# Gated cross-attention followed by a top-2 mixture-of-experts feed-forward layer

A Trainium2 kernel in raw Bass, and a series of changes to it. Each change is traced through the code, then its result is given.

The kernel runs gated cross-attention over 16 batches and then an eight-expert feed-forward over 8 blocks of 512 rows. `schedule()` makes one event list in which unit u is one key tile of one head group, and r is its position among the 52 units of a batch; every engine walks this list in order and acts on the events it has code for. TensorE makes score (S), maximum (MX) and value (PV) products and many small products in the shared PSUM bank `misc`, while ScalarE, VectorE and GpSimd take exponentials, row maxima, norms and splits, and the sync engine packs `kpack` and `qmask` by DMA. After the list TensorE, ScalarE and VectorE share a loop over 256 chunks q, and the last batch's remaining events are attached to values of q by `TAIL_AT`. Order between engines comes from counting semaphores: `read_out` names the read that frees `misc`, and ring counts such as `s_exp`, `s_red` and `s_f2` free the other slots.

## The inputs

The reference program's inputs, by name, type and shape:

~~~text
x: float32 [16, 256, 128]
ctx_1024: float32 [16, 1601, 128]
g_xattn: float32 [1]
g_ffn: float32 [1]
L0_xattn_Wq: float32 [16, 128, 8]
L0_xattn_Wk: float32 [16, 128, 8]
L0_xattn_Wv: float32 [16, 128, 8]
L0_xattn_Wo: float32 [128, 128]
L0_ffn_router_w: float32 [8, 128]
L0_ffn_w1: float32 [8, 512, 128]
L0_ffn_b1: float32 [8, 512]
L0_ffn_w2: float32 [8, 128, 512]
L0_ffn_b2: float32 [8, 128]
~~~

## The kernel

This version passes the check below. Parts that the changes do not touch are left out, as marked.

~~~python
import math
from contextlib import ExitStack
import concourse.bass as bass
import numpy as np
from concourse import mybir
F32 = mybir.dt.float32
F32R = mybir.dt.float32r
I32 = mybir.dt.int32
ALU = mybir.AluOpType
ACT = mybir.ActivationFunctionType
AX = mybir.AxisListType
B, N, D = 16, 256, 128
M = 1601
H, DH = 16, 8
NE, HID = 8, 512
P = 128
SCALE = 0.125
LN_EPS = 1e-5
TOPK_EPS = 1e-8
NT = N // P
TILES = B * NT
HG = 4
NG = H // HG
KT = -(-M // P)
UNITS = NG * KT
WIN = 402
WSTART = [0, 400, 800, M - WIN]
NW = len(WSTART)
KCH = [(0, 401), (401, 400), (801, 400), (1201, 400)]
VCH = [(0, 4), (4, 4), (8, 4), (12, 1)]
VC = DH + 1
VW = VC * (H - 1) + 32
PARTS = 3
MAXROW = PARTS * HG * DH
SCORE_ROWS = MAXROW + 2
LAG = 3
AHEAD = KT + 7
ST_BUFS = 3
MX_BUFS = 3
PT_BUFS = 8
BLK = 512
NBLK = B * N // BLK
BT = BLK // P
HC = HID // P
CHUNKS = NBLK * NE * HC
RING = 4
HP_BUFS = 3
HLAG = 3
CWB = 3
K_PART, Q_PART = (0, 1, 0), (0, 0, 1)
GUESS = float(0x5F3759DF)
NEWTON = 3
NEXT_AT = {0: ("N", "X"), 6: ("X",), 10: ("Q",), 14: ("K", 0), 16: ("K", 1), 18: ("K", 2),
           20: ("K", 3), 23: ("PK", 0), 24: ("PK", 1), 28: ("V", 0), 30: ("V", 1), 32: ("V", 2),
           34: ("V", 3), 36: ("PK", 2), 49: ("PK", 3)}
LAST_AT = {4: ("F1", 1), 8: ("F2",), 12: ("F3",), 14: ("N", "L"), 24: ("L",), 26: ("R",),
           29: ("E",)}
MOE_AT = {34: ("XS", 0), 36: ("W", 0), 39: ("W", 1), 42: ("W", 2), 45: ("W", 3)}
TAIL_AT = {1: ("F1", 1), 4: ("F2",), 6: ("F3",), 7: ("N", "L"), 14: ("L",), 16: ("R",), 18: ("E",)}
EARLY = sum(e[0] == "W" for e in MOE_AT.values())
HALF_AT, TURN_AT = 44, 9
def key_rows(kt):
    return min(P, M - kt * P)
def schedule():
    ev = []
    n_max = HG * NT * NW
    n_groups = B * NG
    def at_batch(e, b):
        return e + (b,) if e[0] == "N" else e[:1] + (b,) + e[1:]
    def last(v):
        return v % KT == KT - 1
    def maxima(v):
        windows = []
        for G, kt in (divmod(v, KT), divmod(v + 1, KT)):
            if G < n_groups:
                windows += [[("MX", G, m)] for m in range(kt * n_max // KT, (kt + 1) * n_max // KT)]
                if kt == KT - 1:
                    windows[-1].append(("MF", G))
        parts = [[] for _ in range(5)]
        for i, w in enumerate(windows):
            parts[i * 5 // len(windows)] += w
        return parts
    ev += [("N", "X", 0)] + [("K", 0, c) for c in range(len(KCH))] + [("X", 0), ("Q", 0)]
    ev += [("PK", 0, 0), ("PK", 0, 1)]
    ev += [("V", 0, c) for c in range(len(VCH))]
    for v in range(0, AHEAD, 2):
        ev += sum(maxima(v), [])
        if v == KT + 1:
            ev += [("MT", 0), ("PK", 0, 2), ("PK", 0, 3)]
    for u in range(B * UNITS):
        b, r = divmod(u, UNITS)
        G = u // KT
        if u % 2 == 0:
            parts = maxima(u + AHEAD)
        copy = [("PC", (u - LAG) // KT)] if u >= LAG and last(u - LAG) else []
        ev += copy * (u % 2) + [("S", u, 0)] + parts.pop(0)
        ev += [("S", u, 1)] + copy * (1 - u % 2) + parts.pop(0)
        if u % 2 and u >= LAG:
            ev += [("PV", v) for v in (u - LAG, u - LAG + 1) if v % 2 or not last(v)]
        elif u % 2 == 0 and u >= LAG and last(u - LAG + 1):
            ev.append(("PV", u - LAG + 1))
        if u % 2:
            ev += parts.pop(0)
        if u % KT == TURN_AT and G + 1 < n_groups:
            ev.append(("MT", G + 1))
        if b + 1 < B and r in NEXT_AT:
            ev.append(at_batch(NEXT_AT[r], b + 1))
        if b > 0 and r in LAST_AT:
            ev.append(at_batch(LAST_AT[r], b - 1))
        if r == HALF_AT:
            ev.append(("F1", b, 0))
        if b == B - 1 and r in MOE_AT:
            ev.append(MOE_AT[r])
    ev += [("PV", B * UNITS - n) for n in range(LAG - 1, 0, -1)] + [("PC", n_groups - 1)]
    return ev, {q: at_batch(e, B - 1) for q, e in TAIL_AT.items()}
def uses_shared_bank(e):
    return e[0] in ("X", "Q", "V", "MT", "F1", "F2", "F3", "L", "R") or e[0] == "K" and e[1] > 0
def build(nc, x, ctxT, gates, wq, wk, wv, woT, rwT, w1T, b1T, w2T, b2T, ident, ehots, out):
# ... lines 119 to 127 left out
    with ctx:
        def sb(name, shape, dt=F32):
            return ctx.enter_context(nc.sbuf_tensor(name, shape, dt))
        def sem(name):
            return ctx.enter_context(nc.semaphore(name))
        def carve(flat, sizes):
            at, parts = 0, []
            for n in sizes:
                parts.append(flat[:, at:at + n])
                at += n
            return parts
# ... lines 139 to 151 left out
        halves = kpack[:, :, :, :].rearrange("p a g m -> p a (g m)")
        def weights(n, ex):
            at = (ex % EARLY * 3 + n) * HID
            return halves[:, ex // EARLY, at:at + HID]
# ... lines 156 to 193 left out
        bank = [ctx.enter_context(nc.psum_tensor(f"bank{i}", [P, BLK], F32)) for i in range(8)]
# ... lines 195 to 214 left out
        s_klo = sem("s_klo")
        s_qd = [[sem(f"s_qd{i}{g}") for g in range(NG)] for i in range(2)]
        s_kd = [[sem(f"s_kd{i}{g}") for g in range(NG)] for i in range(2)]
        s_v = sem("s_v")
        s_mxp = sem("s_mxp")
# ... lines 220 to 222 left out
        s_mxd = [sem("s_mxd0"), sem("s_mxd1")]
        s_st = sem("s_st")
        s_exp = sem("s_exp")
        s_pv = sem("s_pv")
# ... lines 227 to 230 left out
        s_res = sem("s_res")
        s_x2T = sem("s_x2T")
        s_lgt = sem("s_lgt")
        s_lg = sem("s_lg")
        s_pe = sem("s_pe")
        s_cw = sem("s_cw")
        s_wh = sem("s_wh")
        s_wl = sem("s_wl")
        s_xh = sem("s_xh")
        s_xl = sem("s_xl")
        s_hp = sem("s_hp")
# ... lines 242 to 245 left out
        s_cwp = sem("s_cwp")
        s_cwT = sem("s_cwT")
        s_cbp = sem("s_cbp")
        s_cb = sem("s_cb")
        s_yt = sem("s_yt")
        s_acc = sem("s_acc")
        s_tp = sem("s_tp")
        s_o = sem("s_o")
        s_out = sem("s_out")
        signal = {"X": s_xnT, "Q": s_qlo, "K": s_klo, "V": s_v, "MT": s_mxT, "F1": s_conc,
                  "F2": s_concT, "F3": s_res, "L": s_x2T, "R": s_lgt}
        uses = dict.fromkeys(signal, 0)
        uses["K"] = len(KCH)
        read_out = []
        for e in misc_no:
            uses[e[0]] += 1
            read_out.append((signal[e[0]], uses[e[0]]))
        block = ctx.enter_context(nc.Block())
        def waiter(eng):
            seen = {}
            def wait(s, value):
                if value > seen.get(id(s), 0):
                    seen[id(s)] = value
                    eng.wait_ge(s, value)
            return wait
        @block.sync
        def _(eng):
# ... lines 273 to 280 left out
            for dst, src in ((wo_sb, woT), (rw_sb, rwT), (b1_sb, b1T), (b2_sb, b2T),
                             (gate, gates.partition_broadcast(P)), (ehot_f, ehots)):
                eng.dma_start(dst[:, :], src).then_inc(s_w2, 16)
            eng.dma_start(ctx_sb[:, 1, :], ctxT[1]).then_inc(s_ctx[1], 16)
            def load_expert(ex):
                for i, w in enumerate((w1T, w2T)):
                    eng.dma_start(wraw[:, ex % 2, i, :], w[:, ex * HID:(ex + 1) * HID]
                                  ).then_inc(s_wraw[ex % 2], 16)
            def load_after(ex):
                wait(s_wh, ex + 1)
                wait(s_wl, ex + 1)
                load_expert(ex + 2)
            for e in events:
                if e[0] == "PK":
                    b, g = e[1:]
                    wait(s_klo, len(KCH) * (b + 1))
                    wait(s_st, 2 * UNITS * (b - 1))
                    for part in range(PARTS):
                        r = part * HG * DH
                        eng.dma_start(kpack[r:r + HG * DH, b % 2, g, :].bitcast(F32),
                                      khl[g * HG * DH:(g + 1) * HG * DH, K_PART[part], :]
                                      .bitcast(F32)).then_inc(s_kd[b % 2][g], 16)
                    wait(s_fill, min(1 + b, 2))
                    wait(s_qlo, b + 1)
                    for part in range(PARTS):
                        r = part * HG * DH
                        for j in range(HG):
                            h, rj = g * HG + j, r + j * DH
                            eng.dma_start(qmask[rj:rj + DH, b % 2, g, j, :].bitcast(F32),
                                          qhl[h * DH:(h + 1) * DH, Q_PART[part], :]
                                          .bitcast(F32)).then_inc(s_qd[b % 2][g], 16)
                elif e[0] == "V" and e[2] == len(VCH) - 1:
                    b = e[1]
                    if b + 2 < B:
                        wait(s_v, len(VCH) * (b + 1))
                        eng.dma_start(ctx_sb[:, b % 2, :], ctxT[b + 2]).then_inc(s_ctx[b % 2], 16)
                    if b == 0:
                        load_expert(0)
                        load_expert(1)
                elif e[0] == "MT":
                    b, g = divmod(e[1], NG)
                    wait(s_mxT, e[1] + 1)
                    for half_no in range(2):
# ... lines 324 to 333 left out
            for k in range(NBLK):
                wait(s_o, k + 1)
                eng.dma_start(outs[:, k * BT:(k + 1) * BT, :],
                              x_sb[:, k * BT:(k + 1) * BT, :]).then_inc(s_out, 16)
            eng.wait_ge(s_out, 16 * NBLK)
        @block.gpsimd
        def _(eng):
            wait = waiter(eng)
            own = [0]
            def done(ins):
                ins.then_inc(s_pool, 1)
                own[0] += 1
                eng.wait_ge(s_pool, own[0])
            def zero_half(i):
                eng.memset(qmask[:, i, :, :, :].bitcast(F32), 0.0).then_inc(s_fill, 1)
                wait(s_fill, i + 1)
            zero_half(0)
            for e in all_events:
                if e[0] == "W":
                    wait(s_st, 2 * UNITS * (B - 1))
                    ex = e[1]
                    wait(s_wraw[ex % 2], 32 * (ex // 2 + 1))
                    eng.tensor_copy(weights(0, ex), wraw[:, ex % 2, 0, :])
                    eng.tensor_copy(weights(2, ex), wraw[:, ex % 2, 1, :]).then_inc(s_wh, 1)
                elif e[0] == "XS":
                    for g in range(NG):
                        wait(s_kd[(B - 1) % 2][g], 16 * PARTS * ((B - 1) // 2 + 1))
                    wait(s_x2T, BT // NT)
                    eng.tensor_copy(xh[:, 0, :], xn2T[:, 0:BLK]).then_inc(s_xh, 1)
                if e[0] != "N":
                    continue
                if e[1:] == ("X", 1):
                    zero_half(1)
                    eng.memset(kpack[MAXROW:P, :, :, :].bitcast(F32), 1.0).then_inc(s_fill, 1)
                    wait(s_fill, 3)
                _, which, b = e
                i = norm_no[which, b]
                wait(s_seed, i + 1)
                for _ in range(NEWTON):
                    done(eng.tensor_tensor(tmp[:, :], rstd[:, :], rstd[:, :], ALU.mult))
                    done(eng.tensor_tensor(tmp[:, :], tmp[:, :], var[:, :], ALU.mult))
                    done(eng.tensor_scalar(tmp[:, :], tmp[:, :], -0.5, 1.5, ALU.mult, ALU.add))
                    done(eng.tensor_tensor(rstd[:, :], rstd[:, :], tmp[:, :], ALU.mult))
                if i > 0:
                    wait(s_misc, misc_no[norms[i - 1]] + 1)
# ... lines 379 to 391 left out
        def _(eng):
            wait = waiter(eng)
            def misc_bank(e):
                if misc_no[e]:
                    wait(*read_out[misc_no[e] - 1])
            n_mx = 0
            wait(s_w, 16 * N_W)
            def attend(e):
                nonlocal n_mx
                kind = e[0]
                if kind == "S":
                    u, p = e[1:]
                    b, r = divmod(u, UNITS)
                    g, kt = divmod(r, KT)
                    G, c, n = b * NG + g, 2 * u + p, key_rows(kt)
                    wait(s_fill, 3)
                    wait(s_mxd[G % 2], 32 * (G // 2 + 1))
                    wait(s_exp, c - ST_BUFS + 1)
                    eng.matmul(st[c % ST_BUFS][0:n, :],
                               kpack[0:SCORE_ROWS, b % 2, g, kt * P:kt * P + n],
                               qmask[0:SCORE_ROWS, b % 2, g, 2 * p:2 * p + 2, :],
                               start=True, stop=True).then_inc(s_st, 1)
                elif kind == "MX":
                    G, m = e[1:]
# ... lines 416 to 418 left out
                    if m == 0:
                        wait(s_qd[b % 2][g], 16 * PARTS * HG * (b // 2 + 1))
                        wait(s_kd[b % 2][g], 16 * PARTS * (b // 2 + 1))
                    wait(s_red, n_mx - MX_BUFS + 1)
                    eng.matmul(mxp[n_mx % MX_BUFS][:, 0:WIN],
# ... lines 424 to 435 left out
                elif kind == "PV":
# ... lines 437 to 439 left out
                    n = key_rows(kt)
                    wait(s_v, len(VCH) * (b + 1))
                    wait(s_pvs, b * NG + g)
                    for j in range(HG):
                        if j % 2 == 0:
# ... lines 445 to 482 left out
                elif kind == "F1":
                    b, i = e[1:]
                    misc_bank(e)
                    wait(s_pvs, b * NG + 2 * i + 2)
                    for q in range(2 * NT):
                        at = q % NT * 2 + q // NT
# ... lines 489 to 499 left out
                elif kind == "R":
                    b = e[1]
                    misc_bank(e)
                    wait(s_x2T, b + 1)
                    for t in range(NT):
                        i = b * NT + t
# ... lines 506 to 508 left out
                elif kind == "F3":
                    misc_bank(e)
                    wait(s_concT, e[1] + 1)
                    wait(s_w2, 16 * N_W2)
                    for t in range(NT):
                        ins = eng.matmul(misc[:, t * P:(t + 1) * P], concT[:, t * P:(t + 1) * P],
                                         wo_sb[:, :], start=True, stop=True)
                    ins.then_inc(s_misc, 1)
            for e in events:
                attend(e)
            wait(s_exp, 2 * B * UNITS)
            wait(s_red, n_mx)
            wait(s_pvs, B * NG)
            def weight_rows(k):
                wait(s_cw, BT // NT * (k + 1))
                wait(s_o, k - 1)
                wait(s_cwT, k)
                for t in range(BT):
                    ins = eng.transpose(
                        turn[0:2 * NE, t * P:(t + 1) * P],
                        cwhl[:, k * BT + t, :, :].rearrange("p s e -> p (s e)").bitcast(F32),
                        id_sb[:, :])
                ins.then_inc(s_cwp, 1)
            def spread_weights(i):
                k, ex = divmod(i, NE)
                wait(s_cwT, k + 1)
                wait(s_cb, i)
                eng.matmul(spread[:, :], ehot[:, ex, :], cwT[0:2 * NE, k % 2, :],
                           start=True, stop=True).then_inc(s_cbp, 1)
            def turn_back(k):
                wait(s_acc, (NE - 1) * (k + 1))
                wait(s_cwT, min(k + 2, NBLK))
                for t in range(BT):
                    ins = eng.transpose(turn[:, t * P:(t + 1) * P],
                                        acc[:, k % 2, t * P:(t + 1) * P], id_sb[:, :])
                ins.then_inc(s_tp, 1)
            for q in range(CHUNKS + HLAG + 2 * HC):
                i, c = divmod(q, HC)
                if q < CHUNKS:
# ... lines 548 to 550 left out
                    if k == 0 and c == 0:
                        wait(s_wh, ex + 1)
                        wait(s_wl, ex + 1)
                    wait(s_xh, k + 1)
                    wait(s_xl, k + 1)
                    wait(s_hg, q - HP_BUFS + 1)
# ... lines 557 to 590 left out
        def _(eng):
            wait = waiter(eng)
            def packed(b):
                for g in range(NG):
                    wait(s_kd[b % 2][g], 16 * PARTS * (b // 2 + 1))
            def attend(e):
                kind = e[0]
                if kind == "S":
                    u, p = e[1:]
                    c, n = 2 * u + p, key_rows(u % KT)
                    wait(s_st, c + 1)
                    wait(s_pv, (c - PT_BUFS) // 2 + 1)
                    eng.activation(pt[0:n, c % PT_BUFS, :], st[c % ST_BUFS][0:n, :], ACT.Exp,
                                   scale=SCALE).then_inc(s_exp, 1)
                elif kind == "PC":
                    b, g = divmod(e[1], NG)
                    wait(s_pv, KT * (e[1] + 1))
                    if b > 0:
                        wait(s_misc, misc_no["F1", b - 1, g // 2] + 1)
                    cols = slice(g % 2 * N, (g % 2 + 1) * N)
                    eng.activation(pv_sb[:, g // 2, cols], pv[:, cols], ACT.Copy).then_inc(s_pvs, 1)
# ... lines 612 to 614 left out
                elif kind == "L":
                    wait(s_misc, misc_no[e] + 1)
                    eng.activation(xn2T[:, e[1] * N:(e[1] + 1) * N], misc[:, 0:N],
                                   ACT.Copy).then_inc(s_x2T, 1)
                elif kind == "Q":
                    b = e[1]
                    wait(s_misc, misc_no[e] + 1)
                    if b > 0:
                        for g in range(NG):
                            wait(s_qd[(b - 1) % 2][g], 16 * PARTS * HG * ((b - 1) // 2 + 1))
                    eng.activation(qhl[:, 0, :], misc[:, 0:N], ACT.Copy).then_inc(s_qhi, 1)
                elif kind == "K":
                    b, c = e[1:]
                    k0, kn = KCH[c]
                    if b > 0:
                        wait(s_misc, misc_no[e] + 1)
                        packed(b - 1)
                    else:
                        wait(s_k0, c + 1)
                    src = misc if b > 0 else bank[c]
                    eng.activation(khl[:, 0, k0:k0 + kn], src[:, 0:kn], ACT.Copy).then_inc(s_khi, 1)
                elif kind == "V":
# ... lines 637 to 639 left out
                    wait(s_misc, misc_no[e] + 1)
                    wait(s_pv, UNITS * (b - 1))
                    if b == 0:
                        wait(s_init, N_INIT)
# ... lines 644 to 648 left out
                elif kind == "MT":
                    G = e[1]
# ... lines 651 to 653 left out
                    eng.activation(mxT[:, :], misc[0:2 * HG, 0:N], ACT.Copy).then_inc(s_mxT, 1)
                elif kind == "F2":
                    wait(s_misc, misc_no[e] + 1)
                    eng.activation(concT[:, :], misc[:, 0:N], ACT.Copy).then_inc(s_concT, 1)
                elif kind == "N" and e[1:] == ("X", 1):
                    wait(s_w2, 16 * N_W2)
                    eng.activation(tgate[:, :], gate[:, :], ACT.Tanh).then_inc(s_tanh, 1)
                elif kind == "E":
                    b = e[1]
                    l_b = lg[:, b * NT:(b + 1) * NT, :]
                    wait(s_lg, b + 1)
                    eng.activation(l_b, l_b, ACT.Exp).then_inc(s_pe, 1)
            def split_block(k):
                wait(s_hp, HC * NE * (k - 1))
                eng.activation(xh[:, k % 2, :], xn2T[:, k * BLK:(k + 1) * BLK],
                               ACT.Copy).then_inc(s_xh, 1)
            def split_weights(ex):
                wait(s_wraw[ex % 2], 32 * (ex // 2 + 1))
                eng.activation(weights(0, ex), wraw[:, ex % 2, 0, :], ACT.Copy)
                eng.activation(weights(2, ex), wraw[:, ex % 2, 1, :], ACT.Copy).then_inc(s_wh, 1)
            for e in events:
                attend(e)
            wait(s_pv, B * UNITS)
            for q in range(CHUNKS + 2 * HC):
                i, c = divmod(q, HC)
                k, ex = divmod(i, NE)
                if q < CHUNKS:
# ... lines 681 to 684 left out
                    if q % 2 == 0:
                        wait(s_hg, q + 1)
                        wait(s_f2, q - RING + 1)
                        eng.activation(hh[:, q % RING, :], hf[:, q % RING, :],
                                       ACT.Copy).then_inc(s_hh, 1)
                    if c == 0 and k == 0 and EARLY <= ex + 1 < NE:
                        split_weights(ex + 1)
                    if c == 1 and ex == NE - 1 and k + 1 < NBLK:
                        split_block(k + 1)
                i3, c3 = divmod(q - 2 * HC + 1, HC)
                if c3 == 0 and 0 <= i3 < NBLK * NE:
                    if i3 == 0:
                        wait(s_cwp, 1)
# ... lines 698 to 701 left out
                    eng.activation(cwb[:, i3 % CWB, :], spread[:, :], ACT.Copy).then_inc(s_cb, 1)
                if c3 == 2 and i3 >= 0:
                    k3, e3 = divmod(i3, NE)
                    if e3 == 5 and k3 + 1 < NBLK:
                        wait(s_cwp, k3 + 2)
                        wait(s_cbp, NE * k3)
# ... lines 708 to 712 left out
        def _(eng):
            wait = waiter(eng)
            own = [0]
            def done(ins):
                ins.then_inc(s_dve, 1)
                own[0] += 1
                eng.wait_ge(s_dve, own[0])
            def added(i):
                return 0 if i < 0 else (i // NE) * (NE - 1) + i % NE
            def add_to_x(eng, wait, k):
                wait(s_tp, k + 1)
                xb = x_sb[:, k * BT:(k + 1) * BT, :].rearrange("p t d -> p (t d)")
                eng.scalar_tensor_tensor(xb, turn[:, :], tgate[:, 1:2], xb,
                                         ALU.mult, ALU.add).then_inc(s_o, 1)
            def after_own(ins):
                ins.then_inc(s_dve, 1)
                own[0] += 1
            def own_steps():
                eng.wait_ge(s_dve, own[0])
            chains, background = [], []
            def advance(queue):
                if queue and next(queue[0], "over") == "over":
                    queue.pop(0)
            def finish(queue):
                while queue:
                    advance(queue)
            def split_maxima():
                own_steps()
                neg = nmx[:, :].rearrange("p (t j) -> p t j", t=NT)
                after_own(eng.tensor_copy(mxhl[:, :, 0, :], neg))
                yield
                own_steps()
                eng.tensor_tensor(mxhl[:, :, 1, :], neg, mxhl[:, :, 0, :].bitcast(F32),
                                  ALU.subtract).then_inc(s_mxhl, 1)
                yield
            def norm_steps(which, b):
                if which == "X":
                    wait(s_x if b else s_x0, 16)
                else:
                    wait(s_res, b + 1)
                wait(s_xn, NT * norm_no[which, b])
                for t in range(NT):
                    after_own(eng.bn_stats(bst[:, t, :], x_sb[:, b * NT + t, :]))
                yield
                own_steps()
                for t in range(NT):
                    after_own(eng.bn_aggr(stat[:, t, :], bst[:, t, :]))
                yield
                own_steps()
                after_own(eng.tensor_scalar(var[:, :], stat[:, :, 1], LN_EPS, None, ALU.add))
                yield
                own_steps()
                after_own(eng.tensor_scalar(half[:, :], var[:, :].bitcast(I32), 1, None,
                                            ALU.logical_shift_right))
                yield
                own_steps()
                eng.tensor_scalar(rstd[:, :].bitcast(I32), half[:, :], -1.0, GUESS,
                                  ALU.mult, ALU.add).then_inc(s_seed, 1)
                yield
            def per_tile(ap):
                return ap.unsqueeze(2).to_broadcast([P, NT, NE])
            ranks = rank[:, :].unsqueeze(1).to_broadcast([P, NT, NE])
            p1, p2, den, key = (top[:, n, :] for n in range(4))
            def logit_steps(b):
                l_b = lg[:, b * NT:(b + 1) * NT, :]
                own_steps()
                after_own(eng.tensor_reduce(p1, l_b, AX.X, ALU.max))
                yield
                own_steps()
                eng.tensor_tensor(l_b, l_b, per_tile(p1), ALU.subtract).then_inc(s_lg, 1)
                yield
            def routing_steps(b):
                l_b = lg[:, b * NT:(b + 1) * NT, :]
                cwhl_b = cwhl[:, b * NT:(b + 1) * NT, :, :]
                wait(s_pe, b + 1)
                def first_of_largest(value, hot):
                    return (lambda: eng.tensor_reduce(value, l_b, AX.X, ALU.max),
                            lambda: eng.tensor_tensor(eq[:, :, :], l_b, per_tile(value),
                                                      ALU.is_equal),
                            lambda: eng.tensor_tensor(eq[:, :, :], eq[:, :, :], ranks, ALU.mult),
                            lambda: eng.tensor_reduce(key, eq[:, :, :], AX.X, ALU.max),
                            lambda: eng.tensor_tensor(hot, eq[:, :, :], per_tile(key),
                                                      ALU.is_equal))
                one, two = oh1[:, :, :], cw[:, :, :]
                steps = (
                    lambda: eng.tensor_reduce(den, l_b, AX.X, ALU.add),
                    lambda: eng.reciprocal(den, den),
                    lambda: eng.tensor_tensor(l_b, l_b, per_tile(den), ALU.mult),
                    *first_of_largest(p1, one),
                    lambda: eng.scalar_tensor_tensor(l_b, one, -2.0, l_b, ALU.mult, ALU.add),
                    *first_of_largest(p2, two),
                    lambda: eng.tensor_tensor(den, p1, p2, ALU.add),
                    lambda: eng.tensor_scalar(den, den, TOPK_EPS, None, ALU.add),
                    lambda: eng.reciprocal(den, den),
                    lambda: eng.tensor_tensor(p1, p1, den, ALU.mult),
                    lambda: eng.tensor_tensor(p2, p2, den, ALU.mult),
                    lambda: eng.tensor_tensor(one, one, per_tile(p1), ALU.mult),
                    lambda: eng.tensor_tensor(two, two, per_tile(p2), ALU.mult),
                    lambda: eng.tensor_tensor(two, two, one, ALU.add),
                    lambda: eng.tensor_copy(cwhl_b[:, :, 0, :], two))
                for step in steps:
                    own_steps()
                    after_own(step())
                    yield
                own_steps()
                eng.tensor_tensor(cwhl_b[:, :, 1, :], two, cwhl_b[:, :, 0, :].bitcast(F32),
                                  ALU.subtract).then_inc(s_cw, 1)
                yield
            n_mx = 0
            def attend(e):
                nonlocal n_mx
                kind = e[0]
                if kind in ("MT", "X", "L", "E"):
                    finish(chains)
                if kind == "MX":
                    G, m = e[1:]
                    tj, w = divmod(m, NW)
                    wait(s_mxp, n_mx + 1)
                    if m == 0:
                        own_steps()
                    eng.tensor_reduce(mx[:, tj, w:w + 1], mxp[n_mx % MX_BUFS][:, 0:WIN],
                                      AX.X, ALU.max).then_inc(s_red, 1)
                    n_mx += 1
                    advance(chains or background)
                elif kind == "MF":
                    G = e[1]
                    finish(chains)
                    wait(s_red, n_mx)
                    if G > 0:
                        wait(s_misc, misc_no[("MT", G - 1)] + 1)
                    after_own(eng.tensor_reduce(nmx[:, :], mx[:, :, :], AX.X, ALU.max,
                                                negate=True))
                    chains.append(split_maxima())
                elif kind == "N":
                    finish(chains)
                    chains.append(norm_steps(*e[1:]))
                    if e[1:] in (("X", 0), ("L", B - 1)):
                        finish(chains)
                    if e[1:] == ("X", 0):
                        eng.memset(vaug, 1.0).then_inc(s_init, 1)
                        for ex in range(NE):
                            eng.memset(rank[:, ex:ex + 1], float(NE - ex)).then_inc(s_init, 1)
                elif kind == "Q":
                    wait(s_qhi, e[1] + 1)
                    eng.tensor_tensor(qhl[:, 1, :], misc[:, 0:N], qhl[:, 0, :].bitcast(F32),
                                      ALU.subtract).then_inc(s_qlo, 1)
                elif kind == "K":
                    b, c = e[1:]
                    k0, kn = KCH[c]
                    wait(s_khi, len(KCH) * b + c + 1)
                    src = misc if b > 0 else bank[c]
                    eng.tensor_tensor(khl[:, 1, k0:k0 + kn], src[:, 0:kn],
                                      khl[:, 0, k0:k0 + kn].bitcast(F32),
                                      ALU.subtract).then_inc(s_klo, 1)
                elif kind == "F1":
                    i = e[2]
                    wait(s_misc, misc_no[e] + 1)
                    fin = misc[:, :].rearrange("p (q c) -> p q c", c=32)
                    done(eng.reciprocal(rden[:, :], fin[:, :, DH]))
                    if i == 0 and e[1] > 0:
                        wait(s_misc, misc_no["F2", e[1] - 1] + 1)
                    eng.tensor_tensor(
                        conc[:, :, 2 * i:2 * i + 2, :, :].rearrange("p t g j e -> p t (g j) e"),
                        fin[:, :, 0:DH].rearrange("p (t h) e -> p t h e", t=NT),
                        rden[:, :].rearrange("p (t h) -> p t h", t=NT).unsqueeze(3)
                        .to_broadcast([P, NT, H // 2, DH]),
                        ALU.mult).then_inc(s_conc, 1)
                elif kind == "F3":
                    b = e[1]
                    wait(s_misc, misc_no[e] + 1)
                    wait(s_tanh, 1)
                    xb = x_sb[:, b * NT:(b + 1) * NT, :].rearrange("p t d -> p (t d)")
                    eng.scalar_tensor_tensor(xb, misc[:, 0:N], tgate[:, 0:1], xb,
                                             ALU.mult, ALU.add).then_inc(s_res, 1)
                elif kind == "R":
                    b = e[1]
                    wait(s_misc, misc_no[e] + 1)
                    eng.tensor_copy(
                        lg[:, b * NT:(b + 1) * NT, :].rearrange("p t e -> p (t e)"),
                        misc[:, 0:NT * NE]).then_inc(s_lgt, 1)
                    wait(s_init, N_INIT)
                    wait(s_lgt, b + 1)
                    finish(background)
                    chains.append(logit_steps(b))
                elif kind == "E":
                    background.append(routing_steps(e[1]))
                elif kind == "W":
                    split_weights(e[1])
                elif kind == "XS":
                    split_block(e[1])
                    wait(s_w2, 16 * N_W2)
                    done(eng.tensor_copy(ehot[:, :, :],
                                         ehot_f[:, :].unsqueeze(2).to_broadcast([2 * NE, NE, P])))
            def split_block(k):
                wait(s_xh, k + 1)
                eng.tensor_tensor(xl[:, k % 2, :], xn2T[:, k * BLK:(k + 1) * BLK],
                                  xh[:, k % 2, :].bitcast(F32), ALU.subtract).then_inc(s_xl, 1)
            def split_weights(ex):
                wait(s_wh, ex + 1)
                eng.tensor_tensor(weights(1, ex), wraw[:, ex % 2, 0, :],
                                  weights(0, ex).bitcast(F32), ALU.subtract)
                eng.tensor_tensor(w2l[:, ex * HID:(ex + 1) * HID], wraw[:, ex % 2, 1, :],
                                  weights(2, ex).bitcast(F32), ALU.subtract).then_inc(s_wl, 1)
            for e in events:
                attend(e)
            finish(chains)
            for q in range(CHUNKS + 3 * HC):
                i, c = divmod(q, HC)
                k, ex = divmod(i, NE)
                if q < CHUNKS:
                    wait(s_hg, q + 1)
                    wait(s_f2, q - RING + 1)
                    if q % 2 == 0:
                        wait(s_hh, q // 2 + 1)
                    else:
                        done(eng.tensor_copy(hh[:, q % RING, :], hf[:, q % RING, :]))
                    eng.tensor_tensor(hl[:, q % RING, :], hf[:, q % RING, :],
                                      hh[:, q % RING, :].bitcast(F32),
                                      ALU.subtract).then_inc(s_hl, 1)
                    if c == 0 and k == 0 and EARLY <= ex + 1 < NE:
                        split_weights(ex + 1)
                    if c == 1 and ex == NE - 1 and k + 1 < NBLK:
                        split_block(k + 1)
                i3, c3 = divmod(q - 2 * HC, HC)
                if c3 == 0 and 0 <= i3 < NBLK * NE:
                    k3, e3 = divmod(i3, NE)
                    wait(s_f2, HC * (i3 + 1))
                    wait(s_cb, i3 + 1)
                    if e3 == 0:
                        wait(s_tp, k3 - 1)
                        dst = acc[:, k3 % 2, :]
                    else:
                        wait(s_acc, added(i3 - 2))
                        dst = yt[:, i3 % 2, :]
                    eng.scalar_tensor_tensor(dst, yp[i3 % 2][:, :], b2_sb[:, e3:e3 + 1],
                                             cwb[:, i3 % CWB, :], ALU.add, ALU.mult)\
                       .then_inc(s_yt, 1)
                if c3 == 3 and i3 >= 0 and i3 % NE == 1 and 0 < i3 // NE:
                    add_to_x(eng, wait, i3 // NE - 1)
                if q in tail:
                    attend(tail[q])
                advance(chains or background)
            add_to_x(eng, wait, NBLK - 1)
N_W, N_W2 = 4, 6
N_INIT = 1 + NE
_INS = ["x", "ctxT", "gates", "wq", "wk", "wv", "woT", "rwT", "w1T", "b1T", "w2T", "b2T", "ident",
        "ehots"]
def _lay_out(i):
    a = {k: np.asarray(v) for k, v in i.items()}
    heads = lambda w: w.transpose(1, 0, 2).reshape(D, D)
    return {
        "x": a["x"].reshape(B * N, D),
        "ctxT": a["ctx_1024"].transpose(0, 2, 1),
        "gates": np.concatenate([a["g_xattn"], a["g_ffn"]]),
# ... lines 967 to 977 left out
        "ehots": np.tile(np.eye(NE, dtype=np.float32), (2, 1)),
    }
def kernel(**inputs):
# ... lines 981 to 985 left out
    for name in _INS:
        a = np.ascontiguousarray(laid[name])
        arrays[f"in_{name}"] = a
        args.append(nc.dram_tensor(f"in_{name}", a.shape, mybir.dt.from_np(a.dtype),
                                   kind="ExternalInput").ap())
    out = nc.dram_tensor("out_x", (B * N, D), F32, kind="ExternalOutput").ap()
# ... lines 992 to 995 left out
~~~

## The check

Each version is built for the chip and then run in the instruction-level simulator with its race detector on. The run must end, and the outputs must be finite and agree with the reference within bounds. A version can fail by a data race (a PSUM bank conflict among them), a semaphore race, a deadlock, NaN or inf, wrong values, a read of memory that it has not written, or a refusal by the build. The simulator fills memory that was never written with NaN and refuses most reads of bytes that still belong to an earlier tile.

## Change 1, to the kernel above

~~~diff
--- before.py
+++ after.py
@@ -34,7 +34,7 @@
 MAXROW = PARTS * HG * DH
 SCORE_ROWS = MAXROW + 2
 LAG = 3
-AHEAD = KT + 7
+AHEAD = KT + 5
 ST_BUFS = 3
 MX_BUFS = 3
 PT_BUFS = 8
@@ -51,11 +51,11 @@
 GUESS = float(0x5F3759DF)
 NEWTON = 3
 NEXT_AT = {0: ("N", "X"), 6: ("X",), 10: ("Q",), 14: ("K", 0), 16: ("K", 1), 18: ("K", 2),
-           20: ("K", 3), 23: ("PK", 0), 24: ("PK", 1), 28: ("V", 0), 30: ("V", 1), 32: ("V", 2),
-           34: ("V", 3), 36: ("PK", 2), 49: ("PK", 3)}
+           20: ("K", 3), 23: ("PK", 0), 28: ("V", 0), 29: ("PK", 1), 30: ("V", 1), 32: ("V", 2),
+           34: ("V", 3), 37: ("PK", 2), 42: ("PK", 3)}
 LAST_AT = {4: ("F1", 1), 8: ("F2",), 12: ("F3",), 14: ("N", "L"), 24: ("L",), 26: ("R",),
            29: ("E",)}
-MOE_AT = {34: ("XS", 0), 36: ("W", 0), 39: ("W", 1), 42: ("W", 2), 45: ("W", 3)}
+MOE_AT = {38: ("W", 0), 40: ("XS", 0), 42: ("W", 1), 45: ("W", 2), 48: ("W", 3)}
 TAIL_AT = {1: ("F1", 1), 4: ("F2",), 6: ("F3",), 7: ("N", "L"), 14: ("L",), 16: ("R",), 18: ("E",)}
 EARLY = sum(e[0] == "W" for e in MOE_AT.values())
 HALF_AT, TURN_AT = 44, 9
@@ -255,7 +255,6 @@
         signal = {"X": s_xnT, "Q": s_qlo, "K": s_klo, "V": s_v, "MT": s_mxT, "F1": s_conc,
                   "F2": s_concT, "F3": s_res, "L": s_x2T, "R": s_lgt}
         uses = dict.fromkeys(signal, 0)
-        uses["K"] = len(KCH)
         read_out = []
         for e in misc_no:
             uses[e[0]] += 1
@@ -349,17 +348,6 @@
                 wait(s_fill, i + 1)
             zero_half(0)
             for e in all_events:
-                if e[0] == "W":
-                    wait(s_st, 2 * UNITS * (B - 1))
-                    ex = e[1]
-                    wait(s_wraw[ex % 2], 32 * (ex // 2 + 1))
-                    eng.tensor_copy(weights(0, ex), wraw[:, ex % 2, 0, :])
-                    eng.tensor_copy(weights(2, ex), wraw[:, ex % 2, 1, :]).then_inc(s_wh, 1)
-                elif e[0] == "XS":
-                    for g in range(NG):
-                        wait(s_kd[(B - 1) % 2][g], 16 * PARTS * ((B - 1) // 2 + 1))
-                    wait(s_x2T, BT // NT)
-                    eng.tensor_copy(xh[:, 0, :], xn2T[:, 0:BLK]).then_inc(s_xh, 1)
                 if e[0] != "N":
                     continue
                 if e[1:] == ("X", 1):
@@ -663,6 +651,12 @@
                     l_b = lg[:, b * NT:(b + 1) * NT, :]
                     wait(s_lg, b + 1)
                     eng.activation(l_b, l_b, ACT.Exp).then_inc(s_pe, 1)
+                elif kind == "W":
+                    wait(s_st, 2 * UNITS * (B - 1))
+                    split_weights(e[1])
+                elif kind == "XS":
+                    packed(B - 1)
+                    split_block(e[1])
             def split_block(k):
                 wait(s_hp, HC * NE * (k - 1))
                 eng.activation(xh[:, k % 2, :], xn2T[:, k * BLK:(k + 1) * BLK],
~~~

The change lowers AHEAD, reorders NEXT_AT and MOE_AT entries, drops the `uses["K"]` start value, and moves the W and XS copies from GpSimd to ScalarE. Two things are to be checked: whether every read of `misc` for a K chunk is ordered before the next matmul into `misc`, and whether `packed(B - 1)` and the `s_st` wait cover all earlier users of what `split_block` and `split_weights` write.

Starting at zero, `uses["K"]` gives K of batch b, chunk c the `read_out` entry 4(b-1) + c + 1 on `s_klo`, four short of VectorE's count, so that entry holds nothing back. K stands at r = 14, 16, 18 and 20, and MT follows at r = 22. Between any two of these TensorE issues five MX products, each behind `wait(s_red, n_mx - MX_BUFS + 1)`. The fifth waits for the second one's reduce, which VectorE runs after its K subtraction. The Trainium skill, "PSUM — Partial Sum Buffer", calls VectorE's queue strict FIFO, and the subtraction had waited for `s_khi`. Both reads of `misc` are over.

`split_weights` for experts 0 to 3 writes `kpack` half 0, last used by batch 14. `wait(s_st, 2 * UNITS * (B - 1))` asks for 1560, all scores of batches 0 to 14. For XS, `packed(B - 1)` asks for 384 on each `s_kd[1][g]`, 48 from each of eight odd batches, the counts the GpSimd branch asked for. The four PK of batch 15 stand in batch 14, so the counts arrive.

Verdict: it passes the check.

Result: the version passed the check.

## Change 2, on top of change 1

~~~diff
--- before.py
+++ after.py
@@ -56,7 +56,7 @@
 LAST_AT = {4: ("F1", 1), 8: ("F2",), 12: ("F3",), 14: ("N", "L"), 24: ("L",), 26: ("R",),
            29: ("E",)}
 MOE_AT = {38: ("W", 0), 40: ("XS", 0), 42: ("W", 1), 45: ("W", 2), 48: ("W", 3)}
-TAIL_AT = {1: ("F1", 1), 4: ("F2",), 6: ("F3",), 7: ("N", "L"), 14: ("L",), 16: ("R",), 18: ("E",)}
+TAIL_AT = {1: ("F1", 1), 2: ("F2",), 4: ("F3",), 5: ("N", "L"), 10: ("L",), 12: ("R",), 14: ("E",)}
 EARLY = sum(e[0] == "W" for e in MOE_AT.values())
 HALF_AT, TURN_AT = 44, 9
 def key_rows(kt):
@@ -723,13 +723,13 @@
                 own[0] += 1
             def own_steps():
                 eng.wait_ge(s_dve, own[0])
-            chains, background = [], []
-            def advance(queue):
-                if queue and next(queue[0], "over") == "over":
-                    queue.pop(0)
-            def finish(queue):
-                while queue:
-                    advance(queue)
+            chains = []
+            def advance():
+                if chains and next(chains[0], "over") == "over":
+                    chains.pop(0)
+            def finish_chains():
+                while chains:
+                    advance()
             def split_maxima():
                 own_steps()
                 neg = nmx[:, :].rearrange("p (t j) -> p t j", t=NT)
@@ -817,7 +817,7 @@
                 nonlocal n_mx
                 kind = e[0]
                 if kind in ("MT", "X", "L", "E"):
-                    finish(chains)
+                    finish_chains()
                 if kind == "MX":
                     G, m = e[1:]
                     tj, w = divmod(m, NW)
@@ -827,10 +827,10 @@
                     eng.tensor_reduce(mx[:, tj, w:w + 1], mxp[n_mx % MX_BUFS][:, 0:WIN],
                                       AX.X, ALU.max).then_inc(s_red, 1)
                     n_mx += 1
-                    advance(chains or background)
+                    advance()
                 elif kind == "MF":
                     G = e[1]
-                    finish(chains)
+                    finish_chains()
                     wait(s_red, n_mx)
                     if G > 0:
                         wait(s_misc, misc_no[("MT", G - 1)] + 1)
@@ -838,11 +838,10 @@
                                                 negate=True))
                     chains.append(split_maxima())
                 elif kind == "N":
-                    finish(chains)
+                    finish_chains()
                     chains.append(norm_steps(*e[1:]))
-                    if e[1:] in (("X", 0), ("L", B - 1)):
-                        finish(chains)
                     if e[1:] == ("X", 0):
+                        finish_chains()
                         eng.memset(vaug, 1.0).then_inc(s_init, 1)
                         for ex in range(NE):
                             eng.memset(rank[:, ex:ex + 1], float(NE - ex)).then_inc(s_init, 1)
@@ -886,17 +885,13 @@
                         misc[:, 0:NT * NE]).then_inc(s_lgt, 1)
                     wait(s_init, N_INIT)
                     wait(s_lgt, b + 1)
-                    finish(background)
                     chains.append(logit_steps(b))
                 elif kind == "E":
-                    background.append(routing_steps(e[1]))
+                    chains.append(routing_steps(e[1]))
                 elif kind == "W":
                     split_weights(e[1])
                 elif kind == "XS":
                     split_block(e[1])
-                    wait(s_w2, 16 * N_W2)
-                    done(eng.tensor_copy(ehot[:, :, :],
-                                         ehot_f[:, :].unsqueeze(2).to_broadcast([2 * NE, NE, P])))
             def split_block(k):
                 wait(s_xh, k + 1)
                 eng.tensor_tensor(xl[:, k % 2, :], xn2T[:, k * BLK:(k + 1) * BLK],
@@ -909,7 +904,10 @@
                                   weights(2, ex).bitcast(F32), ALU.subtract).then_inc(s_wl, 1)
             for e in events:
                 attend(e)
-            finish(chains)
+            finish_chains()
+            wait(s_w2, 16 * N_W2)
+            done(eng.tensor_copy(ehot[:, :, :],
+                                 ehot_f[:, :].unsqueeze(2).to_broadcast([2 * NE, NE, P])))
             for q in range(CHUNKS + 3 * HC):
                 i, c = divmod(q, HC)
                 k, ex = divmod(i, NE)
@@ -945,7 +943,7 @@
                     add_to_x(eng, wait, i3 // NE - 1)
                 if q in tail:
                     attend(tail[q])
-                advance(chains or background)
+                advance()
             add_to_x(eng, wait, NBLK - 1)
 N_W, N_W2 = 4, 6
 N_INIT = 1 + NE
~~~

The change merges VectorE's `background` queue into `chains`, moves the `ehot` copy behind the event loop, and brings the TAIL_AT entries forward. Two things are to be checked: whether the `ehot` copy is ordered before the first `spread_weights` matmul, and whether `norm_steps` for the last batch raises `s_seed` without needing TensorE to pass the tail's L event.

The `ehot` copy follows `finish_chains()` and goes through `done`, which waits for its own increment before VectorE's q = 0. `spread_weights(0)` waits for `s_cwT` at 1. ScalarE takes the turned weights behind `wait(s_cwp, 1)` at i3 = 0, which is q = 7, and at q = 6 it has passed `wait(s_f2, q - RING + 1)`, a count of 3. `s_f2` counts emptied slots of `hl`, and VectorE fills these in its chunk loop, after the copy. The write precedes the read.

The tail's N is at q = 5: `finish_chains()` empties the list, `norm_steps` enters alone, and `advance()` at q = 5 to 9 takes its five steps, the fifth raising `s_seed` to 32. L is at q = 10. Up to q = 9 VectorE asks for `s_hg` at 10, `s_f2` at 6 and `s_cb` at 1, which count chunks 0 to 9, second products 0 to 5 and expert 0's spread, consumed by ScalarE at q = 7. `weight_rows(0)` asks for `s_cw` at 2, from batches 0 and 1. None of these counts comes from the last batch's L.

Verdict: it passes the check.

Result: the version passed the check.

## Change 3, on top of change 1

~~~diff
--- before.py
+++ after.py
@@ -34,7 +34,7 @@
 MAXROW = PARTS * HG * DH
 SCORE_ROWS = MAXROW + 2
 LAG = 3
-AHEAD = KT + 5
+AHEAD = KT + 7
 ST_BUFS = 3
 MX_BUFS = 3
 PT_BUFS = 8
@@ -51,11 +51,11 @@
 GUESS = float(0x5F3759DF)
 NEWTON = 3
 NEXT_AT = {0: ("N", "X"), 6: ("X",), 10: ("Q",), 14: ("K", 0), 16: ("K", 1), 18: ("K", 2),
-           20: ("K", 3), 23: ("PK", 0), 28: ("V", 0), 29: ("PK", 1), 30: ("V", 1), 32: ("V", 2),
-           34: ("V", 3), 37: ("PK", 2), 42: ("PK", 3)}
+           20: ("K", 3), 23: ("PK", 0), 24: ("PK", 1), 28: ("V", 0), 30: ("V", 1), 32: ("V", 2),
+           34: ("V", 3), 36: ("PK", 2), 49: ("PK", 3)}
 LAST_AT = {4: ("F1", 1), 8: ("F2",), 12: ("F3",), 14: ("N", "L"), 24: ("L",), 26: ("R",),
            29: ("E",)}
-MOE_AT = {38: ("W", 0), 40: ("XS", 0), 42: ("W", 1), 45: ("W", 2), 48: ("W", 3)}
+MOE_AT = {34: ("XS", 0), 36: ("W", 0), 39: ("W", 1), 42: ("W", 2), 45: ("W", 3)}
 TAIL_AT = {1: ("F1", 1), 4: ("F2",), 6: ("F3",), 7: ("N", "L"), 14: ("L",), 16: ("R",), 18: ("E",)}
 EARLY = sum(e[0] == "W" for e in MOE_AT.values())
 HALF_AT, TURN_AT = 44, 9
~~~

The change returns AHEAD, NEXT_AT and MOE_AT to their earlier values, leaving the W and XS copies on ScalarE and `uses["K"]` starting at zero. Two things are to be checked: whether VectorE's K reads of `misc` finish before the next matmul into `misc` under these positions, and whether ScalarE's XS at 34 finds every `s_kd` count that `packed(B - 1)` waits for reachable.

K events stand at r = 14, 16, 18 and 20 and MT at r = 22, and `uses["K"]` at zero leaves each K entry of `read_out` four counts low on `s_klo`. With `AHEAD` at 20 the unit pairs from r = 14 to r = 22 hold five MX windows each, one per part. After K 3 come three MX at r = 21 and two at r = 22, all before MT. The fifth passes `wait(s_red, n_mx - MX_BUFS + 1)`, which covers the second one's reduce. VectorE runs that reduce behind the K subtraction in a queue that the Trainium skill, "PSUM — Partial Sum Buffer", calls strict FIFO. The subtraction has ended, and ScalarE's copy before it through `s_khi`.

PK of batch 15 stands in batch 14 at r = 23, 24, 36 and 49. Eight odd batches add 48 each to `s_kd[1][g]`, the 384 that `packed(B - 1)` asks for. Those PK wait for `s_st` at 1456, `s_klo` at 64 and `s_qlo` at 16, all produced by the end of batch 14. ScalarE's XS passes, and VectorE goes on to MT 63 at r = 35.

Verdict: it passes the check.

Result: the version passed the check.

## Change 4, on top of change 1

~~~diff
--- before.py
+++ after.py
@@ -34,7 +34,7 @@
 MAXROW = PARTS * HG * DH
 SCORE_ROWS = MAXROW + 2
 LAG = 3
-AHEAD = KT + 5
+AHEAD = KT + 7
 ST_BUFS = 3
 MX_BUFS = 3
 PT_BUFS = 8
@@ -58,7 +58,7 @@
 MOE_AT = {38: ("W", 0), 40: ("XS", 0), 42: ("W", 1), 45: ("W", 2), 48: ("W", 3)}
 TAIL_AT = {1: ("F1", 1), 4: ("F2",), 6: ("F3",), 7: ("N", "L"), 14: ("L",), 16: ("R",), 18: ("E",)}
 EARLY = sum(e[0] == "W" for e in MOE_AT.values())
-HALF_AT, TURN_AT = 44, 9
+HALF_AT, TURN_AT = 44, 8
 def key_rows(kt):
     return min(P, M - kt * P)
 def schedule():
@@ -255,6 +255,7 @@
         signal = {"X": s_xnT, "Q": s_qlo, "K": s_klo, "V": s_v, "MT": s_mxT, "F1": s_conc,
                   "F2": s_concT, "F3": s_res, "L": s_x2T, "R": s_lgt}
         uses = dict.fromkeys(signal, 0)
+        uses["K"] = len(KCH)
         read_out = []
         for e in misc_no:
             uses[e[0]] += 1
~~~

The change raises AHEAD to `KT + 7`, lowers TURN_AT to 8, and starts `uses["K"]` at `len(KCH)`. Two things are to be checked: whether the `s_klo` value in `read_out` makes the MT transpose wait for the K read of `misc` just before it, and whether each group's MF event and `split_maxima` come before its MT.

VectorE raises `s_klo` once for each K event, the four of batch 0 included. Those four read `bank[c]` and are no users of `misc`, since `uses_shared_bank` asks for `e[1] > 0`. With the start value 4, K of batch b, chunk c gets the entry 4b + c + 1, exactly VectorE's count after that subtraction. `TURN_AT` at 8 puts MT at r = 21, right behind K 3 at r = 20, and `misc_bank` takes the entry before it, 4b + 4. The subtraction had done `wait(s_khi, len(KCH) * b + c + 1)`, which ScalarE raises with its own read of `misc`. Both reads end before the transpose.

MF of group G + 1 belongs to v = 13G + 25, and `AHEAD` at 20 brings it to unit 13G + 5 for even G and 13G + 6 for odd G. MT of that group stands at 13G + 8. VectorE puts `split_maxima` into `chains` at MF, and at MT `finish(chains)` runs whatever steps are left, so `s_mxhl` is raised. For group 63 MF is in unit 811 and MT in unit 814.

Verdict: it passes the check.

Result: the version passed the check.
